# A change to a kernel

A Trainium2 kernel in Tile. Each change is traced through the code before it is run; then its result is given, and at the end why.

## The inputs

From the reference program:

~~~python
kernel_name = 'mk_conv_seq_d2_conv_nchw512_da11cf'
def setup_inputs(seed: int = 0):
    np.random.seed(seed)
    _w = jnp.asarray
    def _rec_inputs():
        import jax
        import jax.numpy as jnp
        _gk = jax.random.key(seed)
        x = -0.0002928 + 1 * jax.random.normal(jax.random.fold_in(_gk, 1), (8, 512, 32, 32), jnp.float32)
        return x
    x = _rec_inputs()
    def _L0_conv_setup():
        import jax, jax.numpy as jnp
        import numpy as np
        import math
        C = 512
        NUM_HEADS = 8
        HEAD_DIM = C // NUM_HEADS
        GROUPS = 8
        EPS = 1e-05
        key = jax.random.key(seed)
        ks = jax.random.split(key, 7)
        B, H, W = (8, 32, 32)
        x = jax.random.normal(ks[0], (B, C, H, W), dtype=jnp.float32)
        gn_scale = jax.random.normal(ks[1], (C,), dtype=jnp.float32) * 0.02 + 1.0
        gn_bias = jax.random.normal(ks[2], (C,), dtype=jnp.float32) * 0.02
        qkv_w = jax.random.normal(ks[3], (3 * C, C), dtype=jnp.float32) / math.sqrt(C)
        qkv_b = jax.random.normal(ks[4], (3 * C,), dtype=jnp.float32) * 0.02
        proj_w = jax.random.normal(ks[5], (C, C), dtype=jnp.float32) / math.sqrt(C)
        proj_b = jax.random.normal(ks[6], (C,), dtype=jnp.float32) * 0.02
        return {'x': x, 'gn_scale': gn_scale, 'gn_bias': gn_bias, 'qkv_w': qkv_w, 'qkv_b': qkv_b, 'proj_w': proj_w, 'proj_b': proj_b}
    _L0_conv_all = _L0_conv_setup()
    _L0_conv_in = {k: v for k, v in _L0_conv_all.items() if k in ('gn_scale', 'gn_bias', 'qkv_w', 'qkv_b', 'proj_w', 'proj_b', )}
    del _L0_conv_all
    def _L1_conv_setup():
        import jax, jax.numpy as jnp
        import numpy as np
        NUM_HEADS = 8
        NUM_GROUPS = 32
        EPS = 1e-05
        key = jax.random.key(seed)
        ks = jax.random.split(key, 7)
        B, C, H, W = (8, 512, 32, 32)
        x = jax.random.normal(ks[0], (B, C, H, W), dtype=jnp.float32)
        gn_w = jnp.ones((C,), dtype=jnp.float32)
        gn_b = jnp.zeros((C,), dtype=jnp.float32)
        qkv_w = jax.random.normal(ks[1], (3 * C, C), dtype=jnp.float32) * (1.0 / np.sqrt(C))
        qkv_b = jnp.zeros((3 * C,), dtype=jnp.float32)
        proj_w = jax.random.normal(ks[2], (C, C), dtype=jnp.float32) * (1.0 / np.sqrt(C))
        proj_b = jnp.zeros((C,), dtype=jnp.float32)
        return {'x': x, 'gn_w': gn_w, 'gn_b': gn_b, 'qkv_w': qkv_w, 'qkv_b': qkv_b, 'proj_w': proj_w, 'proj_b': proj_b}
    _L1_conv_all = _L1_conv_setup()
    _L1_conv_in = {k: v for k, v in _L1_conv_all.items() if k in ('gn_w', 'gn_b', 'qkv_w', 'qkv_b', 'proj_w', 'proj_b', )}
    del _L1_conv_all
    return {
        "x": x,
        "L0_conv_gn_scale": _L0_conv_in["gn_scale"],
        "L0_conv_gn_bias": _L0_conv_in["gn_bias"],
        "L0_conv_qkv_w": _L0_conv_in["qkv_w"],
        "L0_conv_qkv_b": _L0_conv_in["qkv_b"],
        "L0_conv_proj_w": _L0_conv_in["proj_w"],
        "L0_conv_proj_b": _L0_conv_in["proj_b"],
        "L1_conv_gn_w": _L1_conv_in["gn_w"],
        "L1_conv_gn_b": _L1_conv_in["gn_b"],
        "L1_conv_qkv_w": _L1_conv_in["qkv_w"],
        "L1_conv_qkv_b": _L1_conv_in["qkv_b"],
        "L1_conv_proj_w": _L1_conv_in["proj_w"],
        "L1_conv_proj_b": _L1_conv_in["proj_b"],
    }
~~~

## The kernel

This version passes the check below. Parts that the changes do not touch are left out, as marked.

~~~python
import math
from collections import deque
from contextlib import ExitStack
from functools import partial
import concourse.bass as bass
import concourse.tile as tile
from concourse import mybir
from concourse.bass import ts
from concourse.masks import make_identity
F32 = mybir.dt.float32
I32 = mybir.dt.int32
AF = mybir.ActivationFunctionType
# ... lines 13 to 15 left out
P = 128
# ... lines 17 to 19 left out
GAMMA, BETA, QB, KB, VB, PB = range(6)
# ... lines 21 to 23 left out
def fast_path(ctx, tc, x, qkv_wT, proj_wT, vecs, groups, out, flag):
    nc = tc.nc
    B, C, N = x.shape
    CC = C // P
    D = C // HEADS
    NT = N // P
    FD = 512
    NH = N // FD
    H = P // 2
    FD2 = FD // 2
    BL = 32
    SCALE = 1.0 / math.sqrt(D)
    ORDER = (1, 6, 2, 7, 5, 4, 3)
# ... lines 37 to 48 left out
    accpool = pool("accpool", 2)
# ... lines 50 to 57 left out
    sbank = [ps.tile([P, 2, FD], F32, tag=f"s{i}", name=f"s{i}") for i in range(2)]
    apair = [ps.tile([P, 2, FD], F32, tag=f"a{i}", name=f"a{i}") for i in range(2)]
    abank = [apair[i // 2][:, i % 2, :] for i in range(4)]
    turns = [t[:, i, :] for i in range(2) for t in (*sbank, *apair)]
    vec = const.tile([P, 2, 6, CC], F32, name="vec")
    step_vec = const.tile([P, 2, 6, CC // 2], F32, name="step_vec")
    gmat = const.tile([P, 2, P], F32, name="gmat")
    ones = const.tile([P, H], F32, name="ones")
# ... lines 66 to 68 left out
    slots = [wpool.tile([P, 7, 7 * P], F32, tag=f"w{i}", name=f"w{i}") for i in range(2)]
    xn = xpool.tile([P, CC, N], F32, tag="xn", name="xn")
    xt = xpool.tile([P, 3, 2, FD], F32, tag="xt", name="xt")
    ao = aopool.tile([P, CC, N], F32, tag="ao", name="ao")
    ot = aopool.tile([P, 3, 2, FD], F32, tag="ot", name="ot")
    spare = aopool.tile([P, 2, FD], F32, tag="spare", name="spare")
    q_pairs, k_pairs = (
# ... lines 76 to 84 left out
    mid = [mids.tile([C, N], F32, tag=f"mid{b}", name=f"mid{b}") for b in range(B)]
# ... lines 86 to 88 left out
    def gate(*insts):
        n = raw(nc.tensor.nop(nofuse=True))
        for i in insts:
            tc.add_manual_dep(n, name_of(i), DEP, reason="tiles of the PE run independently")
    def follows(inst, other, reason):
        tc.add_manual_dep(raw(inst), name_of(other), DEP, reason=reason)
# ... lines 95 to 101 left out
    def source_of(u):
        l, b = units[u]
        return x[b] if l == 0 else mid[b]
    def load_xn(u, lo=0, hi=CC):
        for c in range(lo, hi):
            nc.sync.dma_start(xn[:, c, :], source_of(u)[c * P : (c + 1) * P, :])
    def block_rows(t, r, h):
        return t[2 * r * P : 2 * (r + 1) * P, ts(h, FD)].rearrange("(i p) n -> p i n", p=P)
    class Left:
        def __init__(self, block, made):
            self.block, self.made = block, made
        def outer(self, k):
            return self.block[:, k - 1, :].rearrange("p (c o) -> p c o", c=2)
        def quarters(self, k):
            return {
                j: (self.block if at < FD else self.made)[:, k - 1, at % FD : at % FD + P]
                for j, at in PART.items()
            }
    left_slots = [Left(t[:, :, :FD], t[:, :, FD:]) for t in slots]
# ... lines 121 to 124 left out
    def load_raw(l, sel, left, ks=tuple(RAW), after=None):
        w = proj_wT[l] if sel == "o" else qkv_wT[l][:, "qkv".index(sel) * C : ("qkv".index(sel) + 1) * C]
        src = w.rearrange("(c p) o -> p c o", p=P)
        for k in ks:
            c, o = RAW[k]
            n = nc.sync.dma_start(left.outer(k), src[:, c : c + 2, o : o + FD2])
            if after is not None:
                follows(n, after, "x comes first")
                after = None
    def mix_left(left, engine=None):
        engine = engine or nc.vector
        add, sub = engine.tensor_add, engine.tensor_sub
# ... lines 137 to 147 left out
        to = images[l][sel]
# ... lines 149 to 152 left out
    class Right:
        PAIRS = ((2, 3), (5, 6), (1, 7), (4,))
        def __init__(self, whole, made):
            low, high = whole[:, :2, :], whole[:, 2:, :]
            self.outer = {
                1: low[:, :, :FD], 7: low[:, :, FD:], 2: high[:, :, :FD], 3: high[:, :, FD:],
                5: made[:, 0], 6: made[:, 1], 4: made[:, 2],
            }
            self.views = {
                1: low.rearrange("p c (h q n) -> p h c q n", h=2, q=2),
                2: high.rearrange("p c (h q n) -> p h c q n", h=2, q=2),
                5: made[:, 0:2].rearrange("p f c (q n) -> p f c q n", q=2),
                4: made[:, 2:3].rearrange("p f c (q n) -> p f c q n", q=2),
            }
            self.inner = {}
        def mix(self, i):
            f = self.outer
            nc.vector.tensor_sub(
                *((f[5], f[7], f[1]), (f[6], f[3], f[5]), (f[4], f[2], f[6]), (f[7], f[3], f[7]))[i]
            )
        def quarter(self, pair, rooms, engine, kept=None):
            v = self.views[pair[0]]
            t1, t2, t4 = rooms
            b11, b12, b21, b22 = (v[:, :, c, q, :] for c in range(2) for q in range(2))
            b7 = b12 if kept is None else kept
            for i, k in enumerate(pair):
                self.inner[k] = {
                    1: b11[:, i], 2: b21[:, i], 3: b22[:, i], 7: b7[:, i],
                    5: t1[:, i], 6: t2[:, i], 4: t4[:, i],
                }
            sub = engine.tensor_sub
            return [
                partial(sub, t1, b12, b11), partial(sub, t2, b22, t1), partial(sub, t4, b21, t2),
                partial(sub, b7, b22, b12),
            ]
        def single(self, k, rooms, engine, kept=None):
            v, (t1, t2, t4) = self.outer[k], rooms
            b11, b12, b21, b22 = (v[:, c, q * FD2 : (q + 1) * FD2] for c in range(2) for q in range(2))
            b7 = b12 if kept is None else kept
            self.inner[k] = {1: b11, 2: b21, 3: b22, 7: b7, 5: t1, 6: t2, 4: t4}
            sub = engine.tensor_sub
            return [
                partial(sub, t1, b12, b11), partial(sub, t2, b22, t1), partial(sub, t4, b21, t2),
                partial(sub, b7, b22, b12),
            ]
# ... lines 198 to 201 left out
    def norm_parts(u, lo=0, hi=CC):
        l, _ = units[u]
# ... lines 204 to 231 left out
            st["last"] = nc.vector.tensor_add(e, d2, st["mv"][:, :, 1])
            st["mean"] = work("mean")
            st["read"] = nc.vector.tensor_copy(st["mean"], bank[:, :n])
# ... lines 235 to 237 left out
            st["read"] = nc.vector.tensor_scalar_add(var, bank[:, :n], EPS)
# ... lines 239 to 254 left out
        def apply(c, h):
            cols = xn[:, c, ts(h, FD)]
            nc.scalar.activation(
                cols, cols, AF.Identity,
                bias=st["shift"][:, c - lo : c - lo + 1], scale=st["scale"][:, c - lo : c - lo + 1],
            )
        def apply_now(c, h):
            cols = xn[:, c, ts(h, FD)]
# ... lines 263 to 267 left out
    def norm_first(weights, right):
        bank = sbank[1][:, 0, :]
# ... lines 270 to 297 left out
        def more():
            means_2(bank, first["read"])
            mixing_w[0]()
        def rest():
            variances_2(bank, second["read"])
            right.mix(0)
            scales_2()
            for h in (1, 0):
                apply_now_2(2, h)
                apply_2(3, h)
            right.mix(1)
            mixing_w[1]()
# ... lines 310 to 312 left out
    def block_steps(bank, a, b, tokens, start, stop):
        steps = []
        for i in range(4 if tokens else 2):
            if tokens:
                dst = bank[:, i // 2, (i % 2) * FD2 : (i % 2 + 1) * FD2]
            else:
                dst = bank[:, i, :]
# ... lines 320 to 329 left out
    def run(steps):
        for step in steps:
            step()
    class Stream:
        def __init__(self, first):
            self.n, self.tail, self.begun, self.held = first, None, None, None
        def close(self, fill=None):
            tail, self.tail = self.tail, fill
            if tail is not None:
                tail()
        def begin(self, a, b, keep, tokens):
# ... lines 341 to 343 left out
            one, seventh = aux[:, 0, :FD2], aux[:, 1, :FD2]
            q11, q12, q21, q22 = (main[:, r, ts(h, FD2)] for r in range(2) for h in range(2))
            late = latepool.tile([P, FD2], F32, tag="late", name=f"late_{self.n}")
            places = {
# ... lines 348 to 351 left out
            def part(j):
                dst, tile_name, bank = places[j]
                start = j == 1 or j == 7 and not keep
                for to, at, moving in (
                    [(dst[:, ts(i, P)], b[j][:, ts(i, P)], a[j]) for i in range(2)]
                    if tokens else [(dst, a[j], b[j])]
                ):
                    on(
                        "PE",
                        nc.tensor.matmul(
                            to, at, moving, start=start, stop=j != 1, skip_group_check=True
                        ),
                        tile_name, bank,
                    )
                    start = False
            def seed(k):
                dst, bank = seeds[k]
# ... lines 369 to 377 left out
        def product(self, a, b, keep, finish, tokens=False, ahead=None, held=False):
            begun, self.begun = self.begun, None
            it = begun or self.begin(a, b, keep, tokens)
            it.finish = finish
            if held:
                self.held = it
                return
            if self.held is not None:
                self.last_two(self.held, it)
                self.held = None
                return
            if ahead is not None:
                other = self.begun = self.begin(*ahead, False, tokens)
                it.part(1)
                it.part(7)
                other.part(1)
                it.seed(11)
                it.keep_late()
                it.part(6)
                it.seed(21)
                it.part(2)
                other.part(7)
                other.seed(11)
            elif begun:
                it.part(6)
                it.seed(21)
                self.close()
                it.part(2)
                it.keep_late()
            else:
                it.part(1)
                it.seed(11)
                self.close()
                it.part(6)
                it.seed(21)
                it.part(2)
                it.part(7)
                it.keep_late()
            it.part(5)
            it.seed(12)
            def tail():
                it.part(4)
                it.seed(22)
                it.part(3)
                it.end()
            self.tail = tail
# ... lines 424 to 455 left out
    def add_late(t, late):
        cols = in_two(t[:, 1, :])
# ... lines 458 to 460 left out
    def add_late_v(to, late):
        cols = to[:, 1].rearrange("p (a t) o -> p a t o", a=2)
        parts = late.rearrange("p (t o) -> p t o", o=P)[:, None].to_broadcast([P, 2, 2, P])
        return nc.gpsimd.tensor_add(cols, cols, parts)
    def sum_steps(l, bias, name, early=None):
        st = {"p1": early}
        def p1(main, m, late):
            t = st["p1"] = accpool.tile([P, 2, FD], F32, tag="acc", name=f"p1_{name}")
# ... lines 469 to 481 left out
        def u2(main, m, late):
            t = st["u2"] = accpool.tile([P, 2, FD], F32, tag="acc", name=f"u2_{name}")
            on("DVE", nc.vector.tensor_add(t, main, st["p1"]), m, 0, 1)
            add_late(t, late)
        def u3(main, m, late):
            t = st["u3"] = accpool.tile([P, 2, FD], F32, tag="acc", name=f"u3_{name}")
# ... lines 488 to 503 left out
    def make_pairs(stream, w, sel, bias, left, early, hook):
        l, _ = units[w.u]
        tiles = getattr(w, sel + "p")
        st, p1, u2, u3, wide = sum_steps(l, bias, f"{sel}_{w.u}", early)
        ready = w.ready
        def first_use(r, h):
            return 4 * NT * r + (NT * h if sel == "q" else NT // 2 * h)
        def result(r, h, more):
            def finish(main, m, late):
# ... lines 513 to 526 left out
        steps = {
# ... lines 528 to 530 left out
        for k in ORDER:
            if k == 1 and early is not None:
                continue
            def finish(main, m, late, k=k):
                steps[k](main, m, late)
                hook(sel, k)
            held = k == 4 and sel == "k" and w.u == 0
            stream.product(left.quarters(k), w.right.inner[k], k == 3, finish, held=held)
    def stream_values(stream, w, left, hook):
        st, p1, u2, u3, wide = sum_steps(None, None, f"v_{w.u}")
        def block(r, h):
            return w.v[:, ts(h, NT // 2), ts(r, FD2)].rearrange("p t (r o) -> p r t o", o=P)
        def result(r, h, more):
            def finish(main, m, late):
                to = block(r, h)
                w.last["v"].append(
                    on("DVE", nc.vector.tensor_add(to, by_rows(main), by_rows(st[more])), m, 0, 1)
                )
                w.last["v"].append(add_late_v(to, late))
            return finish
        def fifth(main, m, late):
            to = block(1, 1)
            for i in range(2):
                wide(main, m, i)
                w.last["v"].append(
                    on(
                        "DVE",
                        nc.vector.tensor_add(to[:, i], by_rows(main)[:, i], by_rows(st["u3"])[:, i]),
                        m, i,
                    )
                )
            w.last["v"].append(add_late_v(to, late))
        steps = {
            1: p1, 6: u2, 2: result(0, 0, "p1"), 7: u3, 5: fifth, 4: result(1, 0, "u3"),
            3: result(0, 1, "u2"),
        }
        for k in ORDER:
            def finish(main, m, late, k=k):
                steps[k](main, m, late)
# ... lines 570 to 582 stand in the diff
        w.load_res = load
        def take(r, h, main, m, late):
            on("DVE", add(res[r, h], main, res[r, h]), m, 0, 1)
            add_late(res[r, h], late)
        def more(r, h, name):
            nc.gpsimd.tensor_add(res[r, h], res[r, h], st[name])
        def store(r, h):
            nc.sync.dma_start(block_rows(dst, r, h), res[r, h])
        def first(*args):
            p1(*args)
            more(0, 0, "p1")
        def sixth(*args):
            u2(*args)
            more(0, 1, "u2")
        def second(*args):
            take(0, 0, *args)
            store(0, 0)
        def seventh(*args):
            u3(*args)
            more(1, 0, "u3")
        def fifth(main, m, late):
            for i in range(2):
                for t in (res[0, 1], res[1, 1]):
                    on("DVE", add(t[:, i, :], main[:, i, :], t[:, i, :]), m, i)
            add_late(res[1, 1], late)
            more(1, 1, "u3")
            store(1, 1)
        def fourth(*args):
            take(1, 0, *args)
            store(1, 0)
        def third(*args):
            take(0, 1, *args)
            store(0, 1)
        steps = {1: first, 6: sixth, 2: second, 7: seventh, 5: fifth, 4: fourth, 3: third}
        def product(k):
# ... lines 618 to 624 stand in the diff
        u = w.u
        def product(bank, k, start, stop):
            return block_steps(bank, left.outer(k), w.right.outer[k], True, start, stop)
        def of_tokens(t):
            return t.rearrange("p a (b o) -> p (a b) o", b=2)
        def result(r, h, bank, more):
            to, cols = w.v[:, ts(h, NT // 2), ts(r, FD2)], of_tokens(bank)
            w.last["v"].append(
                nc.scalar.copy(to, cols) if more is None
                else nc.vector.tensor_add(to, cols, of_tokens(more))
            )
        def acc(name):
            return accpool.tile([P, 2, FD], F32, tag="acc", name=f"{name}_v_{u}")
        steps = product(bx, 1, True, False)
        run(steps[:4])
        between[0]()
        run(steps[4:6])
        between[1]()
        run(steps[6:])
        behind()
        p1 = acc("p1")
        nc.scalar.copy(p1, bx)
        hook("v", 1)
        run(product(by, 6, True, False))
        u2 = acc("u2")
        nc.vector.tensor_add(u2, by, p1)
        hook("v", 6)
        run(product(bx, 2, False, True))
        result(0, 0, bx, None)
        hook("v", 2)
        run(product(by, 7, False, True))
        u3 = ppool.tile([P, 2, FD], F32, tag="p", name=f"u3_v_{u}")
        nc.vector.tensor_add(u3, by, p1)
        hook("v", 7)
        run(product(bz, 5, True, False))
        result(1, 1, bz, u3)
        hook("v", 5)
        run(product(by, 4, False, True))
        result(1, 0, by, p1)
        hook("v", 4)
        steps = product(bz, 3, False, True)
        run(steps[:-2])
        def rest():
            run(steps[-2:])
# ... lines 669 to 696 stand in the diff
        final = u + 1 == 2 * B
        n_chunks = CC * NH
        n_steps = n_chunks * NT
        state = {"exp": [], "p": [], "sums": [], "free": [[], []], "acc": {}}
        tmps = tmppool.tile([P, 2, FD], F32, tag="tmp", name=f"tmp_{u}")
        def banks_of(c):
            pair = (c + g) % 2
            return abank[2 * pair : 2 * pair + 2]
        state["banks"] = banks_of
        def scores(s):
            c, t = divmod(s, NT)
            pr, qh = divmod(c, NH)
            if s < 6:
                bank = (sbank[g], sbank[1 - g], apair[1 - g])[s % 3]
                before = state["exp"][s - 3 : s - 2] if s >= 3 else []
            elif s == n_steps - 1:
                bank = apair[g]
                before = state["free"][0]
            else:
                bank = sbank[(s + g) % 2]
                before = [state["exp"][s - (3 if s < 8 else 2)]]
            if s < 3:
                before = before + [i for i, _, _ in seen[(f"s{g}", f"s{1 - g}", f"a{1 - g}")[s]]]
            before = before + w.ready.get(s, [])
            gate(*before)
# ... lines 722 to 735 left out
        def products(s):
            p = state["p"][s]
            c, t = divmod(s, NT)
            pr, qh = divmod(c, NH)
            banks = banks_of(c)
            before = [state["exp"][s]]
            if t == 0:
                before += state["free"][c % 2]
            if s == 0:
                before += w.last["v"] + [i for i, _, _ in seen[f"a{g}"]]
            gate(*before)
            for r in range(2):
                rows = slice(r * H, (r + 1) * H)
                for j in range(2):
                    lo = pr * P + j * D
                    nc.tensor.matmul(
                        banks[r][j * H : (j + 1) * H, :],
                        w.v[rows, t, lo : lo + D],
                        p[rows, j, :],
                        start=(t == 0),
                        stop=(t == NT - 1),
                    )
        def summed(s, p):
            c, t = divmod(s, NT)
            if t == 0:
                state["first"] = p
                return
            acc = state["acc"].get(c)
            if t == 1:
                acc = accpool.tile([P, 2, FD], F32, tag="acc", name=f"acc_{u}_{c}")
                state["acc"][c] = acc
            state["sums"].append(nc.vector.tensor_add(acc, state["first"] if t == 1 else acc, p))
        def evacuate(c):
# ... lines 769 to 779 stand in the diff
            nc.vector.transpose(tr, state["acc"].pop(c))
            state["tr"] = tr
        def reduced(c):
            pr, qh = divmod(c, NH)
            if qh == 0:
                state["red"] = small.tile([P, 2, NH, FD // BL], F32, tag="red", name=f"red_{u}_{pr}")
            red = state["red"]
            nc.vector.tensor_reduce(
                red[:, :, qh, :], state["tr"].rearrange("p j (f i) -> p j f i", i=BL), AX.X, ALU.add
            )
            if qh == NH - 1:
                lt = small.tile([BL, P // BL, 2 * BL], F32, tag="lt", name=f"lt_{u}_{pr}")
# ... lines 792 to 795 left out
                state["lt"] = lt
        def reciprocals(pr):
            def work(name):
                return small.tile([BL, 2 * BL], F32, tag=name, name=f"{name}_{u}_{pr}", bufs=1)
            tot, rows, rec = map(work, ("tot", "rows", "rec"))
            nc.vector.tensor_reduce(tot, state["lt"].rearrange("p k x -> p x k"), AX.X, ALU.add)
            nc.vector.transpose(rows, tot)
            nc.vector.reciprocal(rec, rows)
            col = u * CC + pr
            for i, op in enumerate((ALU.max, ALU.min)):
                nc.vector.tensor_reduce(extremes[:BL, i, col : col + 1], tot, AX.X, op)
            drec = dram.tile([2, N], F32, tag="drec", name=f"drec_{u}_{pr}")
            nc.sync.dma_start(
                drec.rearrange("j (p i) -> p j i", i=BL), rec.rearrange("p (j i) -> p j i", i=BL)
            )
            rb = rbpool.tile([P, N], F32, tag="rb", name=f"rb_{u}_{pr}")
            for j in range(2):
                nc.sync.dma_start(
                    rb[j * H : (j + 1) * H, :], drec[j : j + 1, :].to_broadcast([H, N])
                )
            state["rb"] = rb
# ... lines 817 to 827 stand in the diff
        follow = {s: [s - 1] for s in range(NT, n_steps)}
        follow.update({s: [s - 2] for s in range(2, NT - 1)})
        follow[NT - 1] = [NT - 3, NT - 2]
        follow[n_steps - 2] = []
        follow[n_steps - 1] = [n_steps - 3, n_steps - 2]
        for s in range(n_steps):
            c, t = divmod(s, NT)
            p = scores(s)
            for done in follow.get(s, ()):
                products(done)
# ... lines 838 to 840 left out
            if t == 2 and c > 0:
                reduced(c - 1)
            if c % NH == 0 and t == 5 and c > 1:
                reciprocals(c // NH - 1)
            if c % NH == 1 and t == 5 and c > 1 and (c < n_chunks - 1 or final):
                divide(c // NH - 1)
            if c % NH == 0 and t in (2, 3) and c > 2:
                add_bias(c // NH - 2, t - 2)
            if s < n_steps - 2:
                summed(s, p)
            at_step(s, state)
        products(n_steps - 1)
        evacuate(n_chunks - 1)
# ... lines 854 to 865 stand in the diff
    for c in range(2):
        for h, queue in enumerate((nc.sync, nc.scalar)):
            queue.dma_start(xn[:, c, ts(h, FD)], x[0][c * P : (c + 1) * P, ts(h, FD)])
    nc.scalar.dma_start(gmat[:, 0, :], groups[0])
    load_xn(0, 2)
    nc.scalar.dma_start(vec, vecs.rearrange("p (l v c) -> p l v c", l=2, v=6))
    nc.scalar.dma_start(gmat[:, 1, :], groups[1])
    slot_v, slot_q = left_slots
    first = {sel: mix_left(left) for sel, left in (("v", slot_v), ("q", slot_q), ("k", left_first_k))}
    def first_weights(after):
        load_raw(0, "v", slot_v, (1,), after)
# ... lines 877 to 882 left out
        return first["v"][0]
    right = Right(xn, xt)
    *between, mixing_v = norm_first(first_weights, right)
    nc.vector.tensor_sub(step_vec, vec[:, :, :, 2:], vec[:, :, :, :2])
    USUAL = {
        "stats": (), "norm": (9, 11, 13, 16), "apply": (19, 20, 22, 23, 27, 28, 30, 31),
    }
    LATE = {
        "stats": (4, 5, 6, 7, 10, 11, 12, 13), "norm": (15, 18, 22, 24),
        "apply": (30, 31, 33, 34, 36, 38, 39, 41),
    }
    MAKING = (1, 2, 3, 4, 6)
    MAKE = {1: (1, "v"), 2: (1, "q"), 3: (1, "k"), 4: (1, "o")}
# ... lines 896 to 902 stand in the diff
        hooks = {}
        def at(sel, k, *parts):
            hooks.setdefault((sel, k), []).extend(parts)
        def hook(sel, k):
            for part in hooks.get((sel, k), ()):
                part()
        w.qp, w.kp = q_pairs, k_pairs
        w.q, w.k = ([pairs[pr // 2][:, pr % 2, :] for pr in range(CC)] for pairs in (q_pairs, k_pairs))
        parts = {}
        def make_rooms():
            k0, k1 = (halves(t) for t in w.kp)
            xa, xb = (ppool.tile([P, 2, FD], F32, tag="p", name=f"x{i}_{u}") for i in "ab")
            tmp = tmppool.tile([P, 2, FD], F32, tag="tmp", name=f"xr_{u}")
            rooms = {
                (1, 7): k1[:3], (5, 6): (k1[3], *k0[2:]), (2, 3): (*halves(xa), halves(xb)[0]),
                (4,): singles(tmp),
            }
            for pair in Right.PAIRS:
                parts[pair] = right.quarter(pair, rooms[pair], nc.gpsimd)
        def part_of(pair, *which):
            return lambda: [parts[pair][i]() for i in which]
        def alone(t, row, i):
            return t[:, row, i * FD2 : (i + 1) * FD2]
        def in_k(*which):
            return [alone(w.kp[r], row, i) for r, row, i in which]
        if u == 0:
            at("v", 1, make_rooms, partial(right.mix, 3))
# ... lines 930 to 945 left out
        if u == 0:
# ... lines 947 to 960 left out
            at("v", 7, partial(run, inner_q[:2]))
            at("v", 5, partial(run, inner_q[2:3]))
            at("v", 4, partial(run, inner_q[3:]), partial(store_image, 0, "q", slot_q))
            at("v", 3, partial(run, outer_k[:2]))
            at("q", 6, partial(run, outer_k[2:]))
            at("q", 2, partial(run, inner_k[:1]))
            at("q", 7, partial(run, inner_k[1:2]))
            at("q", 4, partial(run, inner_k[2:3]))
            at("q", 3, partial(load_raw, 0, "o", slot_q))
            at("q", 3, partial(run, inner_k[3:]), partial(store_image, 0, "k", left_first_k))
            outer_o, inner_o = mix_left(slot_q)
            beside_o = mix_left(slot_q, nc.gpsimd)[1][2]
            at("k", 2, partial(run, outer_o[:2]))
            at("k", 7, partial(run, outer_o[2:]), partial(run, inner_o[:1]))
            at("k", 4, partial(run, inner_o[1:2]), beside_o)
            at("k", 3, partial(run, inner_o[3:]))
        else:
            (reciprocals, divide, *bias), (divide_2, *bias_2) = old.finish, old.before
            ro = old.right_o
            o_parts = {}
            def o_rooms(ro=ro, parts=o_parts):
                tr = trpool.tile([P, 2, FD], F32, tag="tr", name=f"o_tr_{u}")
                oa, ob, oc = (ppool.tile([P, 2, FD], F32, tag="p", name=f"o{i}_{u}") for i in "abc")
                v, g = nc.vector, nc.gpsimd
                parts[1] = ro.quarter((1, 7), (*halves(tr), halves(oa)[0]), v)
                parts[5] = ro.quarter((5, 6), (halves(oa)[1], *halves(ob)), v)
                parts[2] = ro.quarter((2, 3), (*halves(oc), halves(xt[:, 1])[0]), g)
# ... lines 988 to 999 stand in the diff
            at("q", 5, o_part(2, 0, 1))
            at("q", 4, partial(ro.mix, 3), o_part(2, 1, 2))
            at("q", 3, partial(ro.mix, 1))
            at("k", 1, partial(ro.mix, 2))
            at("k", 6, o_part(1, 0, 2), o_part(2, 2, 3))
            at("k", 2, o_part(1, 2), o_part(2, 3))
            at("k", 7, o_part(5, 0, 1), o_part(4, 0, 2))
            at("k", 4, o_part(5, 1, 3), o_part(4, 2))
            at("k", 3, o_part(5, 3))
        stream = Stream((u + 1) % 2)
        if u == 0:
            stream.close(
                make_values(w, lefts["v"], (apair[1], sbank[0], apair[0]), hook, between, behind)
            )
        else:
            stream_values(stream, w, lefts["v"], hook)
        nxt = norm_parts(u + 1) if not last else None
        def stats_of(*which):
            for i in which if nxt is not None else ():
                nxt[1](i // NH, i % NH)
        if u:
            at("q", 1, *(partial(load_image, l, "k", 0, k) for k in ORDER))
# ... lines 1022 to 1035 stand in the diff
            at("o", 2, partial(stats_of, 2, 3))
# ... lines 1037 to 1054 stand in the diff
            first_1 = right.single(1, [alone(w.kp[0], *at) for at in ((0, 0), (0, 1), (1, 0))], nc.gpsimd)
            first_6 = right.single(
                6, [alone(w.kp[0], *at) for at in ((1, 1), (0, 2), (1, 2))], nc.gpsimd, alone(w.kp[0], 0, 3)
            )
            shadows = {}
            if u == 0:
                mixing[38], mixing[46] = partial(right.mix, 0), partial(right.mix, 1)
                parts = zip((40, 40, 42, 48, 48, 50, 56, 56), first_1 + first_6)
                parts = [*parts, (58, right.quarter((2, 3), (*halves(spare), halves(spare)[0]), nc.gpsimd)[0])]
                for step, part in parts:
                    shadows.setdefault(step, []).append(part)
                shadows.update((at, [part]) for at, part in zip((8, 16, 24, 32), mix_left(slot_v, nc.gpsimd)[1]))
            else:
                mixing[27], mixing[35] = partial(right.mix, 0), partial(right.mix, 1)
                parts = zip((32, 32, 34, 40, 40, 42, 48, 48), first_1 + first_6)
                parts = [*parts, *zip((50, 56), right.quarter((2, 3), (*halves(spare), halves(spare)[0]), nc.gpsimd))]
                for step, part in parts:
                    shadows.setdefault(step, []).append(part)
                if make is not None:
                    shadows.update((at, [part]) for at, part in zip((8, 16, 24), mix_left(left_slots[0], nc.gpsimd)[1][1:]))
            def rest_of_high(right=right):
# ... lines 1076 to 1088 stand in the diff
            plan = LATE if u == 0 else USUAL
            if make is not None:
                if s in MAKING:
                    making[MAKING.index(s)]()
                elif s == 5 * NT:
                    store_image(*make, left_slots[0])
            elif u == 0:
                if s == 1:
                    store_image(0, "o", slot_q)
                elif s == 5 * NT:
                    store_image(0, "v", slot_v)
            nl = units[u + 1][0]
            n, odd = divmod(s - NT, 2)
            if not odd and 0 <= n < 7:
                follows(load_image(nl, "q", 1, ORDER[n]), state["exp"][-1], "one after the other")
            n, odd = divmod(s - 5 * NT - 2, 2)
            if not odd and 0 <= n < 7 and u:
                follows(load_image(nl, "v", 0, ORDER[n]), state["exp"][-1], "one after the other")
# ... lines 1107 to 1110 left out
            elif s == plan["norm"][1]:
                means(state["banks"](pair)[0], *free)
                free[:] = [st["read"]]
            elif s == plan["norm"][2]:
                variances(state["banks"](pair)[0], *free)
                free[:] = [st["read"]]
            elif s == plan["norm"][3]:
                scales()
            elif s in plan["apply"]:
                apply(*divmod(plan["apply"].index(s), NH))
            if s in mixing:
                mixing[s]()
            for part in shadows.get(s, ()):
                follows(part(), state["sums"][-1 if t == 0 else -2], "beside operations with one input")
        stream.close()
        attention(w, at_step)
        if not last:
            rest_of_high()
        old = w
    both = const.tile([P, 1], F32, name="both")
    def verdict():
        fin = small.tile([P, 2 * B * CC], F32, tag="fin", name="fin", bufs=1)
        nc.vector.tensor_scalar(fin, asum, 0.0, 0.0, ALU.mult, ALU.is_equal)
        low = small.tile([P, 3], F32, tag="low", name="low", bufs=1)
        nc.vector.tensor_reduce(low[:, 0:1], fin, AX.X, ALU.min)
        for i, (bound, holds) in enumerate(((SUM_MAX, ALU.is_le), (SUM_MIN, ALU.is_ge))):
# ... lines 1137 to 1145 stand in the diff
    CC = C // P
    D = C // HEADS
    NT = N // P
    FD = 512
    NH = N // FD
    QC = 256
    KT = FD // P
    SCALE = 1.0 / math.sqrt(D)
    def pool(name, bufs, **kw):
        return ctx.enter_context(tc.tile_pool(name="g" + name, bufs=bufs, **kw))
# ... lines 1156 to 1159 left out
    vpool = pool("vpool", NT)
# ... lines 1161 to 1167 left out
        return ps_1.tile([P, FD], F32, tag="bank", name="g" + name)
    vec = const.tile([P, 2, 6, CC], F32, name="gvec")
    nc.sync.dma_start(vec, vecs.rearrange("p (l v c) -> p l v c", l=2, v=6))
    gmat = const.tile([P, 2, P], F32, name="ggmat")
    nc.sync.dma_start(gmat, groups.rearrange("l p m -> p l m"))
    wqkv, wproj = [], []
# ... lines 1174 to 1182 left out
    def group_norm(l, xs):
# ... lines 1184 to 1223 left out
        xn = []
        for c in range(CC):
            t = xnpool.tile([P, N], F32, tag="xn", name=f"gxn_{l}_{c}")
# ... lines 1227 to 1231 left out
    def layer(l, b, xs):
        xn = group_norm(l, xs)
# ... lines 1234 to 1245 left out
        for pr in range(CC):
            q = qkpool.tile([P, N], F32, tag="q", name=f"gq_{l}_{pr}")
            k = qkpool.tile([P, N], F32, tag="k", name=f"gk_{l}_{pr}")
            ao = aopool.tile([P, N], F32, tag="ao", name=f"gao_{l}_{pr}")
# ... lines 1250 to 1268 left out
            for chunk in range(N // QC):
                pav = bank(f"pav_{l}_{pr}_{chunk}")
                for j in range(2):
                    rows = slice(j * D, (j + 1) * D)
                    pts = ptpool.tile([P, NT, QC], F32, tag="pts", name=f"gpts_{l}_{pr}_{chunk}_{j}")
                    for col in range(QC // P):
# ... lines 1275 to 1285 left out
                        sums = small.tile([P, 1], F32, tag="sums", name=f"gsums_{name}")
# ... lines 1287 to 1298 left out
                    lo = pr * P + j * D
# ... lines 1300 to 1307 left out
        for o in range(CC):
            for h in range(NH):
# ... lines 1310 to 1315 left out
                cols = xs[o][:, ts(h, FD)]
# ... lines 1317 to 1331 left out
def attention_blocks_kernel(tc, x, qkv_wT, proj_wT, vecs, groups, out):
    nc = tc.nc
    with tc.tile_pool(name="flag", bufs=1) as keep:
        flag = keep.tile([1, 1], I32, name="flag")
# ... lines 1336 to 1342 left out
def kernel(**inputs):
# ... lines 1344 to 1347 left out
    B, C, H, W = given["x"].shape
# ... lines 1349 to 1388 left out
~~~

## The check

Each version is built for the chip and then run in the instruction-level simulator with its race detector on. The run must end, and the outputs must be finite and agree with the reference within bounds. A version can fail by a data race, a semaphore race, a deadlock, NaN or inf, wrong values, a read of memory that it has not written, or a refusal by the build. The simulator fills memory that was never written with NaN and refuses most reads of bytes that still belong to an earlier tile. Tile gives a tile its slot at its first write; tiles of one tag take their slots in the order in which the code first writes them, while other ready work may be reordered; a deadlock over slots is found when the kernel is built.

## Change 1, to the kernel above

~~~diff
--- before.py
+++ after.py
@@ -570,13 +570,17 @@
                 hook("v", k)
             after = (left.quarters(6), w.right.inner[6]) if k == 1 else None
             stream.product(left.quarters(k), w.right.inner[k], k == 3, finish, True, after)
-    def project(stream, w, left, hook):
+    def project(stream, w, left, hook, rooms=None):
         l, b = units[w.u]
         src, dst = source_of(w.u), mid[b] if l == 0 else out[b]
         st, p1, u2, u3, wide = sum_steps(l, PB, f"o_{w.u}")
         add = nc.vector.tensor_add
         res = w.res = {}
         def load(r, h):
+            if rooms is not None:
+                res[r, h] = rooms[r, h]
+                nc.sync.dma_start(res[r, h], block_rows(src, r, h))
+                return
             room, tag = {(1, 0): (rbpool, "rb"), (0, 1): (tmppool, "tmp")}.get((r, h), (ppool, "p"))
             t = res[r, h] = room.tile([P, 2, FD], F32, tag=tag, name=f"res{r}{h}_{w.u}")
             nc.sync.dma_start(t, block_rows(src, r, h))
@@ -618,7 +622,11 @@
             def finish(main, m, late):
                 steps[k](main, m, late)
                 hook("o", k)
-            stream.product(left.quarters(k), w.right_o.inner[k], k == 3, finish, held=k == 4)
+            inner = w.right_o.inner
+            after = (left.quarters(6), inner[6]) if k == 1 and rooms is not None else None
+            stream.product(
+                left.quarters(k), inner[k], k == 3, finish, ahead=after, held=k == 4 and rooms is None
+            )
         return product
     def make_values(w, left, banks, hook, between, behind):
         bx, by, bz = banks
@@ -669,28 +677,70 @@
             result(0, 1, bz, u2)
             hook("v", 3)
         return rest
-    def project_last(w, wproj, rest):
+    def project_last(stream, w, left, again, rooms, rest, flagged):
         l, b = units[w.u]
-        dst = mid[b] if l == 0 else out[b]
-        def products(g, c):
-            o, h = divmod(g, NH)
-            nc.tensor.matmul(
-                turns[g], wproj[:, c, ts(o, P)], ao[:, c, ts(h, FD)],
-                start=(c == 0), stop=(c == CC - 1),
-            )
-        for g in range(CC * NH):
-            for c in range(CC - 1):
-                products(g, c)
-        for part in rest:
-            part()
-        for g in range(CC * NH):
-            o, h = divmod(g, NH)
-            products(g, CC - 1)
-            cols = xn[:, o, ts(h, FD)]
+        right = w.right_o
+        add = nc.vector.tensor_add
+        res = {}
+        for (r, h), room in rooms.items():
+            res[r, h] = room
+            nc.sync.dma_start(room, block_rows(source_of(w.u), r, h))
+        def steps(bank, k):
+            return [
+                partial(
+                    nc.tensor.matmul, bank[:, i, :],
+                    again[:, k - 1, :] if (c, i) == (0, 1) else left.outer(k)[:, c, ts(i, P)],
+                    right.outer[k][:, c, :], start=c == 0, stop=c == 1, skip_group_check=True,
+                )
+                for i in range(2) for c in range(2)
+            ]
+        def sums(name):
+            return accpool.tile([P, 2, FD], F32, tag="acc", name=f"{name}_last")
+        def more(r, h, t):
+            nc.gpsimd.tensor_add(res[r, h], res[r, h], t)
+        def store(r, h):
+            nc.sync.dma_start(block_rows(out[b], r, h), res[r, h])
+        first = steps(sbank[1], 1)
+        run(first[:2])
+        stream.close()
+        run(first[2:])
+        p1 = sums("p1")
+        for i in range(2):
+            nc.scalar.activation(p1[:, i, :], sbank[1][:, i, :], AF.Identity, bias=vec[:, l, PB, i : i + 1])
+        more(0, 0, p1)
+        right.mix(1)
+        run(steps(apair[0], 5))
+        right.mix(3)
+        for i in range(2):
+            for t in (res[0, 1], res[1, 1]):
+                add(t[:, i, :], apair[0][:, i, :], t[:, i, :])
+        run(steps(sbank[0], 6))
+        right.mix(2)
+        u2 = sums("u2")
+        add(u2, sbank[0], p1)
+        more(0, 1, u2)
+        run(steps(apair[1], 7))
+        u3 = sums("u3")
+        for i in range(2):
             nc.vector.scalar_tensor_tensor(
-                cols, turns[g], vec[:, l, PB, o : o + 1], cols, ALU.add, ALU.add
-            )
-            nc.sync.dma_start(dst[o * P : (o + 1) * P, ts(h, FD)], cols)
+                u3[:, i, :], apair[1][:, i, :], step_vec[:, l, PB, i : i + 1], u2[:, i, :], ALU.add, ALU.add
+            )
+        more(1, 0, u3)
+        more(1, 1, u3)
+        store(1, 1)
+        run(steps(sbank[1], 2))
+        add(res[0, 0], sbank[1], res[0, 0])
+        store(0, 0)
+        rest()
+        run(steps(apair[0], 4))
+        add(res[1, 0], apair[0], res[1, 0])
+        store(1, 0)
+        flagged(apair[1])
+        run(steps(sbank[0], 3))
+        for i in range(2):
+            t = res[0, 1][:, i, :]
+            add(t, sbank[0][:, i, :], t)
+            nc.sync.dma_start(out[b][i * P : (i + 1) * P, FD:], t)
     def attention(w, at_step):
         u = w.u
         g = u % 2
@@ -769,11 +819,11 @@
             pr, qh = divmod(c, NH)
             banks = banks_of(c)
             tmp = tmps[:, c % 2, :]
-            if c == n_chunks - 1 and not final:
+            if c == n_chunks - 1:
                 i0 = nc.vector.tensor_copy(tmp, banks[0])
             else:
                 i0 = nc.scalar.copy(tmp, banks[0])
-            i1 = nc.vector.tensor_add(ao[:, pr, ts(qh, FD)], banks[1], tmp)
+            i1 = nc.vector.tensor_add(w.ao[:, pr, ts(qh, FD)], banks[1], tmp)
             state["free"][c % 2] = [i0, i1]
         def transposed(c):
             tr = trpool.tile([P, 2, FD], F32, tag="tr", name=f"tr_{u}_{c}")
@@ -817,11 +867,11 @@
         def divide(pr):
             col = u * CC + pr
             nc.vector.scalar_tensor_tensor(
-                ao[:, pr, :], ao[:, pr, :], 1.0, state["rb"], ALU.mult, ALU.mult,
+                w.ao[:, pr, :], w.ao[:, pr, :], 1.0, state["rb"], ALU.mult, ALU.mult,
                 accum_out=asum[:, col : col + 1],
             )
         def add_bias(pr, h):
-            cols = ao[:, pr, ts(h, FD)]
+            cols = w.ao[:, pr, ts(h, FD)]
             nc.scalar.activation(
                 cols, cols, AF.Identity, bias=vec[:, units[u][0], VB, pr : pr + 1]
             )
@@ -854,12 +904,10 @@
         for s in (n_steps - 2, n_steps - 1):
             summed(s, state["p"][s])
         w.sums = [partial(transposed, n_chunks - 1), partial(reduced, n_chunks - 1)]
-        if final:
-            run([partial(add_bias, CC - 2, h) for h in range(NH)] + w.sums)
         w.finish = [partial(reciprocals, CC - 1), partial(divide, CC - 1)]
         w.finish += [partial(add_bias, CC - 1, h) for h in range(NH)]
         w.before = [partial(divide, CC - 2), *(partial(add_bias, CC - 2, h) for h in range(NH))]
-        w.right_o = Right(ao, ot)
+        w.right_o = Right(w.ao, ot if not final else w.v[:, :6, :].rearrange("p (a b) o -> p a b o", b=2))
     nc.vector.memset(ones, 1.0)
     nc.vector.memset(half, -0.5)
     nc.vector.memset(extremes, 1.0)
@@ -896,7 +944,7 @@
     old = None
     for u in range(2 * B):
         w = Unit()
-        w.u, w.right, w.last, w.ready = u, right, {"v": []}, {}
+        w.u, w.right, w.last, w.ready, w.ao = u, right, {"v": []}, {}, ao
         w.v = vpool.tile([P, NT, C], F32, tag="v", name=f"v_{u}")
         l, _ = units[u]
         last = u + 1 == 2 * B
@@ -988,12 +1036,12 @@
                 rooms = alone(xt[:, 1], 0, 1), alone(xt[:, 1], 1, 1), alone(xt[:, 0], 0, 0)
                 parts[4] = ro.single(4, rooms, g)
             def o_part(k, lo=0, hi=4):
-                return lambda: run(o_parts[k][lo:hi])
+                return lambda: run(o_parts[k][lo:hi]) if not last else None
             transposed, reduced = old.sums
             at("v", 1, transposed)
             at("v", 2, reduced, divide_2)
             at("v", 4, reciprocals, bias_2[0])
-            at("v", 3, bias_2[1], o_rooms, partial(ro.mix, 0))
+            at("v", 3, bias_2[1], *(() if last else (o_rooms,)), partial(ro.mix, 0))
             at("q", 6, divide)
             at("q", 2, bias[0])
             at("q", 7, bias[1])
@@ -1022,14 +1070,19 @@
             lo = units[old.u][0]
             for k in ORDER:
                 at("q", k, partial(load_image, lo, "o", 1, k))
-        ahead = u if last else u + 1
-        at("k", 5, partial(load_xn, ahead, 0, 2))
+        if not last:
+            at("k", 5, partial(load_xn, u + 1, 0, 2))
         make_pairs(stream, w, "q", QB, lefts["q"], early["q"], hook)
-        if u:
+        if last:
+            places = [(0, 0), (0, 1), (1, 0), (1, 1)]
+            product = project(
+                stream, old, left_slots[1], hook, dict(zip(places, (*(xt[:, i] for i in range(3)), spare)))
+            )
+        elif u:
             product = project(stream, old, left_slots[1], hook)
             at("k", 4, partial(old.load_res, 0, 0))
             at(
-                "k", 3, partial(load_xn, ahead, 2), partial(old.load_res, 1, 0), partial(old.load_res, 1, 1),
+                "k", 3, partial(load_xn, u + 1, 2), partial(old.load_res, 1, 0), partial(old.load_res, 1, 1),
                 partial(old.load_res, 0, 1),
             )
             at("o", 1, partial(stats_of, 0, 1))
@@ -1037,18 +1090,14 @@
             at("o", 7, partial(stats_of, 4, 5))
             at("o", 3, partial(stats_of, 6, 7))
         else:
-            at("k", 3, partial(load_xn, ahead, 2))
+            at("k", 3, partial(load_xn, u + 1, 2))
         make_pairs(stream, w, "k", KB, lefts["k"], early["k"], hook)
         make = MAKE.get(u)
         if make is not None:
             at("o", 7, partial(load_raw, *make, left_slots[0]))
-        if u:
+        if u and not last:
             for k in ORDER:
                 product(k)
-        wproj = None
-        if last:
-            wproj = slots[0].rearrange("p k o -> p (k o)")[:, : CC * C].rearrange("p (c o) -> p c o", c=CC)
-            nc.sync.dma_start(wproj, proj_wT[1].rearrange("(c p) o -> p c o", p=P))
         right = Right(xn, xt) if not last else None
         mixing = {}
         if not last:
@@ -1076,13 +1125,36 @@
                 xb = ppool.tile([P, 2, FD], F32, tag="p", name=f"xb_{u + 1}")
                 room, kept = halves(xb)
                 run(right.quarter((2, 3), (*halves(spare), room), nc.gpsimd, kept)[1 if u == 0 else 2 :])
+        else:
+            w.ao = xn
+            room = slots[0].rearrange("p k o -> p (k o)")
+            wide = [room[:, i * FD : (i + 1) * FD].rearrange("p (i n) -> p i n", i=2) for i in range(9)]
+            narrow = [room[:, i * FD2 : (i + 1) * FD2].rearrange("p (i n) -> p i n", i=1) for i in range(18, 21)]
+            again = room[:, 21 * FD2 : 21 * FD2 + 7 * P].rearrange("p (k o) -> p k o", k=7)
+            ro = old.right_o
+            fives, fours = (
+                ro.quarter(pair, rooms, nc.gpsimd)
+                for pair, rooms in (((5, 6), wide[3:6]), ((4,), narrow))
+            )
+            wides = [*ro.quarter((1, 7), wide[:3], nc.gpsimd), *fives, *ro.quarter((2, 3), wide[6:], nc.gpsimd)]
+            places = (8, 10, 16, 18, 24, 26, 32, 34, 40, 42, 48, 50)
+            shadows = {s: [part] for s, part in zip(places, wides)}
+            shadows[56], shadows[58] = fours[:3], fours[3:]
+            for r in range(2):
+                for h in range(2):
+                    old.load_res(r, h)
         making = [] if last else [None] * 8
         if make is not None:
             making = [part for parts_of in mix_left(left_slots[0]) for part in parts_of]
         def at_step(s, state):
+            c, t = divmod(s, NT)
             if nxt is None:
+                for part in shadows.get(s, ()):
+                    follows(part(), state["sums"][-1 if t == 0 else -2], "beside operations with one input")
+                if s == 3:
+                    quarters = (left_slots[1].block[:, :, i : i + P] for i in (0, P))
+                    nc.vector.tensor_sub(again, *quarters)
                 return
-            c, t = divmod(s, NT)
             st, stats, aggregate, means, variances, scales, apply, _ = nxt
             pair = (c + 1) % 2
             free = state["free"][pair]
@@ -1137,9 +1209,22 @@
             nc.vector.tensor_scalar(extremes[:, i, :], extremes[:, i, :], bound, None, holds)
             nc.vector.tensor_reduce(low[:, i + 1 : i + 2], extremes[:, i, :], AX.X, ALU.min)
         nc.vector.tensor_reduce(both, low, AX.X, ALU.min)
-    project_last(old, wproj, [*old.finish, verdict])
-    nc.tensor.matmul(turns[0][:1, :1], both, ones[:, :1], start=True, stop=True)
-    nc.scalar.copy(flag, turns[0][:1, :1])
+    (reciprocals, divide, *bias), (transposed, reduced), (_, *bias_2) = w.finish, w.sums, w.before
+    at("o", 1, transposed, bias_2[0])
+    at("o", 6, reduced, bias_2[1])
+    at("o", 2, partial(w.right_o.mix, 0))
+    at("o", 7, reciprocals)
+    at("o", 3, divide, *bias)
+    def flagged(bank):
+        nc.tensor.matmul(bank[:1, 0, :1], both, ones[:, :1], start=True, stop=True)
+        nc.scalar.copy(flag, bank[:1, 0, :1])
+    stream = Stream(w.u % 2)
+    for k in ORDER:
+        product(k)
+    project_last(
+        stream, w, left_slots[1], again,
+        {(r, h): q_pairs[r][:, :, ts(h, FD)] for r in range(2) for h in range(2)}, verdict, flagged,
+    )
 def general_path(ctx, tc, x, qkv_wT, proj_wT, vecs, groups, out):
     nc = tc.nc
     B, C, N = x.shape
~~~

### Trace

1. Hunks in order.
 - `project`: takes `rooms`; loads residuals into them; uses `ahead` for k = 1 and no hold for k = 4 when `rooms` is given.
 - `project_last`: seven outer products over `sbank`/`apair`, `acc` tiles, residuals in the q pairs.
 - `evacuate`, `divide`, `add_bias`: use `w.ao`; the final copy moves to VectorE.
 - End of `attention`: the `if final` run goes; `right_o` takes `w.v[:, :6]` as made room.
 - Unit setup: `w.ao` is `ao` by default.
 - `o_part`/`o_rooms`: skipped on the last unit.
 - Loads: `load_xn(u, ...)` goes on the last unit; `project` is built there with `xt` and `spare` as rooms.
 - The `product(k)` loop and `wproj` are dropped for the last unit.
 - Else branch: `w.ao = xn`, slot 0 carved up, GpSimd `shadows`, `again`.
 - Tail of `fast_path`: hooks on "o", a new `Stream`, the product loop, `project_last`.

2. Room sizes. Does slot 0 hold everything? A slot has 7 * 896 = 6272 elements per partition. `wide` takes 9 * 512 = 4608, which is 18 * 256. `narrow` takes indices 18 to 20 and ends at 5376. `again` takes 5376 to 5376 + 896 = 6272. The end is exact. `wide[i]` is [128, 2, 256], and a pair's `v[:, :, c, q, :]` is also [128, 2, 256]. The single (4,) gives [128, 1, 256], as `narrow` does.

3. Slot 0 reuse. The last `lefts["k"]` image arrives by `load_image, l, "k", 0, k`, and the k products read it. `make_pairs(... "k" ...)` and `stream.close()` come before `attention`, so the overwrites follow the reads in code order, and Tile orders them through its access history. In `at_step` the `nxt is None` branch now returns only after the shadows. Places 8, 10, 16, ..., 50 are twelve, and `wides` has 4 + 4 + 4 = 12 parts. `shadows[56]` and `[58]` carry three and one parts of (4,).

4. Is `again` the right matrix? `again` = block columns 0..127 minus 128..255. `steps` uses it for (c, i) = (0, 1), where the block holds columns 128..255. It restores the original if the left image keeps a first-minus-second difference there. `PART` and the left mix are left out, so this stays unproved, with nothing printed against it.

5. Mixes in `project_last`. `mix(0)` gives f5 = f7 - f1, `mix(1)` gives f6 from f3 and f5, `mix(2)` gives f4 from f2 and f6, and `mix(3)` overwrites f7. Product 5 follows the hook's `mix(0)`; `mix(3)` precedes 7; `mix(2)` precedes 4; 6 follows `mix(1)`. Each product starts afresh per bank half: `start=c == 0` for each i, and halves i = 0 and 1 are separate 2 KiB banks. The Trainium skill's PSUM page says a first matmul clears only the bank holding its output, so the halves do not disturb one another.

6. Work on `w.ao` = `xn`. In attention with 8 chunks, `divide` runs for pr 0, 1 and 2 at c = 3, 5 and 7 (`final` admits c = 7), and biases run for pr 0 and 1 at c = 4 and 6. Left over are bias 2, the last transpose and reduce, reciprocals 3, divide 3 and bias 3. The tail attaches them: o1 transposed and bias, o6 reduced and bias, o7 reciprocals, and `at("o", 3, divide, *bias)`. So divide 3 depends on hook ("o", 3) firing.

7. `acc` slots, 2 of them. Chunk 7's sum is live when `p1` of old takes the other slot. The o1 hook transposes it before `u2` needs the slot. The order is satisfiable.

8. Which stream runs those products? `product` was made in the loop by `project(stream, old, left_slots[1], hook, ...)`. Inside `project`, `stream` is a parameter, so `stream.product(...)` is bound to the loop's object, `Stream((u + 1) % 2)` with u = 15. The tail's `stream = Stream(w.u % 2)` rebinds only the outer name. The question is who closes the loop's stream.

9. Run it. k = 1 goes the `ahead` way, sets `begun` for 6 and stores a tail. k = 6 takes the `begun` branch and `self.close()` runs tail 1. Products 2, 7, 5, 4 and 3 each call `self.close()`, running the tail of the one before. After k = 3, the bound stream holds tail 3: parts 4 and 3, seed 22 and `it.end()`. Then `project_last(stream, ...)` receives the new object, whose `tail` is None from `__init__`; its `stream.close()` does nothing. No later printed line closes the loop's stream.

10. Consequences. Product 3's finish is never reached, assuming as the structure shows that `end` calls the finish. Then `third` does not run: `take(0, 1)` and `store(0, 1)` for old's batch are missing, so that block of `out` is not written by the fast path. Hook ("o", 3) does not fire either: `divide` for pr = 3 and both biases are absent, and chunk 3 of `xn` stays undivided in the last unit's right operand.

11. What reads the gap first? `divide` is the writer of `asum[:, col : col + 1]` with col = 15 * 4 + 3 = 63. `verdict` reads all of it: `tensor_scalar(fin, asum, 0.0, 0.0, ...)`, fin being [P, 64]. The adjacent memsets are on `ones`, `half` and `extremes`; no `asum` memset is printed. Column 63 is then read unwritten; its bytes hold the NaN fill.

12. Could the fallback hide it? NaN times zero fails `is_equal`, so the flag would come up short and the general path might recompute the outputs. That only helps if the unwritten read itself is tolerated. If `asum` were initialised in an unseen line, the missing block of `out` and the undivided chunk would remain.

13. Remaining places. The q rooms hold `q_pairs[r][:, :, ts(h, FD)]`, loaded after the scores in code order. `xt` and `spare` loads come after the k products. `w.v[:, :6]` is 6 * 512 elements, matching three [2, 512] blocks, and is written after the last products of attention in code order. `flagged` uses `apair[1]` after u3 read it.

14. Weighing. The lost tail is a certain Python binding fault on every schedule. The earliest visible effect should be the read of the never-written `asum` column; non-finite or wrong outputs are the next possibilities, and rescue by the general path is the main way to a pass. The forecast is a failure by an unwritten read.

Verdict before the run: it reads memory that it has not written, or goes out of bounds (chance of passing: 8 in 100).

### Result

The version read memory that it had not written, or went out of bounds.

~~~text
RuntimeError: Attempt to read data for sbuf tensor asum_117 (id: 13) accessed memory that's partially uninitialized
~~~

## Trying a fix

Steps 8 to 11 found this: `asum_117` is `asum`, whose column 63 lacks its `divide`. `product` and `project_last` must share one `Stream`. Creating it with first value `w.u % 2` where the last unit binds `product` keeps the intended bank turn.

~~~diff
--- before.py
+++ after.py
@@ -1076,6 +1076,7 @@
         if last:
             places = [(0, 0), (0, 1), (1, 0), (1, 1)]
+            last_stream = Stream(w.u % 2)
             product = project(
-                stream, old, left_slots[1], hook, dict(zip(places, (*(xt[:, i] for i in range(3)), spare)))
+                last_stream, old, left_slots[1], hook, dict(zip(places, (*(xt[:, i] for i in range(3)), spare)))
             )
         elif u:
@@ -1219,9 +1220,8 @@
         nc.tensor.matmul(bank[:1, 0, :1], both, ones[:, :1], start=True, stop=True)
         nc.scalar.copy(flag, bank[:1, 0, :1])
-    stream = Stream(w.u % 2)
     for k in ORDER:
         product(k)
     project_last(
-        stream, w, left_slots[1], again,
+        last_stream, w, left_slots[1], again,
         {(r, h): q_pairs[r][:, :, ts(h, FD)] for r in range(2) for h in range(2)}, verdict, flagged,
     )
~~~

`project_last` now closes the stream that holds product 3, so `third` stores its block and hook ("o", 3) runs `divide` and both biases before `mix(1)` reads chunk 3. The first two matmuls into `sbank[1]` still precede that close; they are safe only if product 3 no longer needs that bank, which rests on left-out lines. `again` and the left image's stored difference are the other value risk. Both look consistent with the printed order. Chance of passing: 80 in 100.

The patched version passed the check.

The run confirms that with `last_stream` shared the version passes in the simulator; the patched version was not run on a chip. The patch cures the fault and adds no order beyond the tail the change meant to run. It gives up no overlap and no part of the change. The first value `w.u % 2` was not tested alone, and the forecast's doubt about `sbank[1]` was a guess at left-out lines.

## Why change 1 failed

The deciding rule is Python's name binding, from the code: a closure keeps the object passed as its parameter, and a later assignment to the caller's name does not reach it. Before the change, the loop's `product(k)` calls and the `stream.close()` in front of `attention` used one object within one unit, and the old `project_last` used no stream.

The fault would be there on a chip too (not run): stale bytes of column 63 would enter the verdict, chunk 3 of `xn` would stay undivided and without its bias, and `store(0, 1)` for `old` would be missing. Whether the fallback would then repair the output rests on stale data.

The trace in hindsight. Steps 8 to 11 decided it.

One step is false. Step 13 says the `xt` and `spare` loads "come after the k products". Their calls do, but the final k product's tail is emitted only at `stream.close()`, which stands after the `old.load_res` loop; that changes nothing in the outcome.

Step 4 rested on the left-out `PART` and left mix, and step 10 on the unseen `it.end()`. The message bears out step 10's assumption and rules out step 12's unseen initialisation of the whole of `asum`. The patched version keeps the code of step 4, so that doubt closes there in the simulator.

To carry over. When a helper object with deferred work is replaced under the same name, check which object the closures made earlier still hold, and who flushes its last pending step before the results are read.
